# A change to a kernel

A Trainium2 kernel in Tile for eight cores. Each change is traced through the code before it is run; then its result is given, and at the end why.

## The inputs

From the reference program:

~~~python
kernel_name = 'mk_decoder_postln_d1_seqx_r8_e80d7c'
~~~

The reference program's inputs, by name, type and shape, before any split over the cores:

~~~text
x: bfloat16 [8, 256, 128]
ctx_1024: bfloat16 [8, 256, 128]
L0_attn_ln_scale: bfloat16 [128]
L0_attn_ln_bias: bfloat16 [128]
L0_attn_qkv_kernel: bfloat16 [128, 3, 1024]
L0_attn_out_kernel: bfloat16 [1024, 128]
L0_xattn_Wq: bfloat16 [128, 128]
L0_xattn_Wk: bfloat16 [128, 128]
L0_xattn_Wv: bfloat16 [128, 128]
L0_xattn_gru_wih: bfloat16 [384, 128]
L0_xattn_gru_whh: bfloat16 [384, 128]
L0_xattn_gru_bih: bfloat16 [384]
L0_xattn_gru_bhh: bfloat16 [384]
L0_xattn_slot_norm_w: bfloat16 [128]
L0_xattn_input_norm_w: bfloat16 [128]
L0_ffn_w_g: bfloat16 [128, 8]
L0_ffn_c_fc: bfloat16 [8, 128, 512]
L0_ffn_c_proj: bfloat16 [8, 512, 128]
~~~

## The kernel

This version passes the check below.

~~~python
from contextlib import ExitStack
import ml_dtypes
import numpy as np
from concourse import bass, mybir
from concourse.replica_groups import get_cc_xor_peer_info
BF = mybir.dt.bfloat16
F32 = mybir.dt.float32
FR = mybir.dt.float32r
U32 = mybir.dt.uint32
A = mybir.AluOpType
ACT = mybir.ActivationFunctionType
X = mybir.AxisListType.X
SH = ("core_a", "core_b", "hbm")
def input_shard_spec():
    return {"x": (None, SH, None), "ctx_1024": (SH, None, None)}
def _consts():
    q = np.arange(128)
    grp = (q % 32) // 8
    s = q % 8
    k = np.arange(32)
    ml = np.zeros((128, 128), np.float32)
    mr = np.zeros((128, 32), np.float32)
    for b in range(4):
        ml[b] = grp == b
        mr[b] = np.where(k // 8 == b, 0.0, -1e10)
    for a in range(8):
        ml[4 + a] = s == a
        mr[4 + a] = np.where(k % 8 <= a, 0.0, -1e10)
    mr = np.tile(np.repeat(mr, 8, axis=1), (1, 2))
    strict = (q[:, None] < q[None, :]).astype(np.float32)
    incl = (q[:, None] <= q[None, :]).astype(np.float32)
    brow = np.zeros((128, 128), np.float32)
    brow[:2] = 1.0
    e = np.zeros((128, 2), np.float32)
    e[0] = np.float32(ml_dtypes.bfloat16(1e-6))
    e[1] = np.float32(1e-6) - e[0]
    return np.concatenate([ml, mr, strict, incl, brow, e], axis=1).astype(ml_dtypes.bfloat16)
def kernel(tc, ins, outs):
    nc = tc.nc
    out = outs[0]
    V, S, G, T = nc.vector, nc.scalar, nc.gpsimd, nc.tensor
    i = {k.replace("L0_", ""): v for k, v in ins.items()}
    ctab = nc.inline_tensor(_consts(), name="ctab")
    with tc.sbuf_pool(name="w", bufs=1) as wp, ExitStack() as es:
        pools = ExitStack()
        es.enter_context(pools)
        pp = pools.enter_context(tc.psum_pool(name="ps", bufs=4))
        pd = pools.enter_context(tc.psum_pool(name="pd", bufs=2))
        def sb(shape, dt, name):
            return wp.tile(shape, dt, name=name)
        def ps(name, dt=F32):
            return pp.tile([128, 512 if dt == F32 else 1024], dt, name=name, tag="ps")
        def ps2(name):
            return pd.tile([128, 2, 512], F32, name=name, tag="pd")
        sched = tc.manual_schedule(engines={mybir.EngineType.PE, mybir.EngineType.Activation, mybir.EngineType.DVE, mybir.EngineType.Pool})
        sched.__enter__()
        ARS, LNEXP, EXP, GELU = "abs_reciprocal_sqrt_and_small", "natural_log_exp_and_others", "exp_and_others", "gelu_and_others"
        S.preload_act_table_set(ARS)
        epst = sb([128, 3], F32, "epst")
        for n, v in enumerate((1e-6, 1e-5, 64e-5)):
            V.memset(epst[:, n:n + 1], v)
        xs = sb([128, 2, 128], BF, "xs")
        nc.sync.dma_start(out=xs[:], in_=i["x"].rearrange("s (p t) d -> (s p) t d", t=2))
        cb = sb([128, 1026], BF, "cb")
        idn = sb([128, 128], BF, "idn")
        mL, mR = cb[:, 0:128], cb[:, 128:640]
        strict, incl, brow, epsr = cb[:, 640:768], cb[:, 768:896], cb[:, 896:1024], cb[:, 1024:1026]
        lnr = [sb([2, 128], BF, f"lnr{n}") for n in range(2)]
        lnv = sb([128, 4], F32, "lnv")
        def lnload(n, e=G):
            nm = ["attn_ln_scale", "attn_ln_bias", "xattn_slot_norm_w", "xattn_input_norm_w"][n]
            e.dma_start(out=lnr[n // 2][n % 2:n % 2 + 1, :], in_=i[nm].rearrange("(o p) -> o p", o=1))
        lnload(0)
        lnload(1, nc.sync)
        wqkv = sb([128, 3, 1024], BF, "wqkv")
        for n in range(3):
            if n == 2:
                nc.sync.dma_start(out=cb[:], in_=ctab[:, :])
            nc.sync.dma_start(out=wqkv[:, n], in_=i["attn_qkv_kernel"][:, n])
        ctx = sb([128, 2, 128], BF, "ctx")
        nc.sync.dma_start(out=ctx[:], in_=i["ctx_1024"].rearrange("o (p t) d -> (o p) t d", t=2))
        wo = sb([128, 8, 128], BF, "wo")
        nc.sync.dma_start(out=wo[:], in_=i["attn_out_kernel"].rearrange("(t p) d -> p t d", p=128))
        wi = sb([128, 6, 128], BF, "wi")
        nc.sync.dma_start(out=wi[:, 0:3], in_=i["xattn_gru_wih"].rearrange("(t p) d -> p t d", p=128))
        nc.sync.dma_start(out=wi[:, 3:6], in_=i["xattn_gru_whh"].rearrange("(t p) d -> p t d", p=128))
        fc = sb([128, 8, 512], BF, "fc")
        pj = sb([128, 8, 4, 128], BF, "pj")
        def ffn_load(h):
            S.dma_start(out=fc[:, 4 * h:4 * h + 4], in_=i["ffn_c_fc"][4 * h:4 * h + 4].rearrange("e d h -> d e h"))
            S.dma_start(out=pj[:, 4 * h:4 * h + 4].rearrange("p e t d -> p (e t) d"),
                        in_=i["ffn_c_proj"][4 * h:4 * h + 4].rearrange("e (t p) d -> p (e t) d", p=128))
        mhalf = sb([128, 2], F32, "mhalf")
        V.memset(mhalf[:], -0.5)
        V.memset(idn[:], 1.0)
        ones = sb([128, 512], BF, "ones")
        V.memset(ones[:], 1.0)
        brs = sb([1, 384], BF, "brs")
        bh = sb([128, 384], BF, "bh")
        V.memset(bh[:], 0.0)
        stepf = sb([8, 8], BF, "stepf")
        V.memset(stepf[:], 1.0)
        g = sb([128, 8, 2, 128], BF, "g")
        rhs2 = sb([8, 16], BF, "rhs2")
        V.memset(rhs2[:], 0.0)
        vw = sb([128, 2, 386], BF, "vw")
        V.memset(vw[:, :, 0:2], 1.0)
        pid = nc.vector.partition_id()
        G.affine_select(out=idn[:], in_=idn[:], pattern=[[1, 128]], compare_op=A.is_equal, fill=0.0, base=0, channel_multiplier=-1)
        iot = sb([128, 8], F32, "iot")
        G.iota(iot[:], pattern=[[1, 8]], base=0, channel_multiplier=0, allow_small_or_imprecise_dtypes=True)
        G.affine_select(out=stepf[:], in_=stepf[:], pattern=[[1, 8]], compare_op=A.is_gt, fill=0.0, base=0, channel_multiplier=-1)
        w3 = sb([128, 3, 128], BF, "w3")
        wg = sb([128, 8], BF, "wg")
        class LN:
            def __init__(self, src, name, eps, outt, lnexp=False):
                self.__dict__.update(src=src, name=name, eps=eps, outt=outt, lnexp=lnexp)
            def alloc(self):
                self.st = [sb([128, 6], F32, f"{self.name}st{t}") for t in range(2)]
                self.mv = sb([128, 2, 2], F32, f"{self.name}mv")
                self.ve = sb([128, 2], F32, f"{self.name}ve")
                self.r = sb([128, 2], F32, f"{self.name}r")
            def st1(self, t):
                V.bn_stats(out=self.st[t][:], in_=self.src[:, t])
            def ag(self, t):
                V.bn_aggr(out=self.mv[:, t], in_=self.st[t][:])
            def rstd(self):
                var = self.mv[:, :, 1]
                if self.lnexp:
                    S.activation(self.ve[:], var, ACT.Ln, bias=self.eps)
                    S.activation(self.r[:], self.ve[:], ACT.Exp, scale=-0.5)
                else:
                    S.activation(self.r[:], var, ACT.Abs_reciprocal_sqrt, bias=self.eps)
            def stats2(self):
                self.alloc()
                for f in (self.st1, self.ag):
                    for t in range(2):
                        f(t)
                self.rstd()
            def apply(self, t):
                V.tensor_scalar(self.outt[:, t], self.src[:, t], self.mv[:, t, 0:1], self.r[:, t:t + 1], op0=A.subtract, op1=A.mult)
        L = [ps2(f"L{hf}") for hf in range(2)]
        def heat(n, dst, c=512):
            for _ in range(n):
                T.matmul(dst[:, 0:c], lhsT=ones[:, 0:128], rhs=ones[:, 0:c], start=True, stop=True)
        heat(6, ps("warm"))
        xn = sb([128, 2, 128], BF, "xn")
        plv = ps("plv", BF)
        xT = sb([128, 2, 16, 8], BF, "xT")
        ln = LN(xs, "l0", epst[:, 0:1], xn)
        ln.stats2()
        S.preload_act_table_set(LNEXP)
        T.transpose(plv[:, 0:2], lnr[0][:], idn[0:2, 0:2])
        pv_ = []
        for t in range(2):
            ln.apply(t)
            p = ps(f"pxT{t}", BF)
            T.transpose(p[:, 0:128], xn[:, t], idn[:])
            pv_.append(p[:, 0:128].rearrange("p (s j) -> p j s", s=8))
        V.tensor_copy(lnv[:, 0:2], plv[:, 0:2])
        heat(2, L[0][:, 0])
        V.tensor_scalar(xT[:, 0], pv_[0], lnv[:, 0:1], lnv[:, 1:2], op0=A.mult, op1=A.add)
        S.activation(xT[:, 1], pv_[1], ACT.Identity, scale=lnv[:, 0:1], bias=lnv[:, 1:2])
        idr = sb([128, 128], FR, "idr")
        V.tensor_copy(idr[:], idn[:])
        epsf = sb([128, 2], F32, "epsf")
        V.tensor_copy(epsf[:], epsr)
        lnload(2)
        lnload(3)
        for n, nm in enumerate(["Wq", "Wk", "Wv"]):
            G.dma_start(out=w3[:, n], in_=i["xattn_" + nm][:, :])
        bih, bhh = i["xattn_gru_bih"], i["xattn_gru_bhh"]
        G.dma_start(out=brs[0:1, 0:384], in_=bih.rearrange("(o p) -> o p", o=1))
        G.dma_start(out=bh[0:1, :], in_=bhh.rearrange("(o p) -> o p", o=1))
        G.dma_start(out=wg[:], in_=i["ffn_w_g"][:, :])
        x1 = sb([128, 2, 128], BF, "x1")
        cnt_all = sb([8, 16], BF, "cnt_all")
        cnt = sb([1, 16], BF, "cnt")
        G.memset(g[:], 0.0)
        before = sb([8, 1], BF, "before")
        cc = es.enter_context(tc.collective(replica_groups=[list(range(8))], shared_outs=[x1[:], cnt_all[:], g[:]], sems=3))
        r1, r2, r3 = cc.sems
        xTf = xT[:].rearrange("p t j s -> p (t j s)")
        qT = sb([128, 8, 256], BF, "qT")
        kTa = sb([128, 8, 256], BF, "kTa")
        va = sb([128, 2, 1024], BF, "va")
        E = sb([128, 2, 2, 32, 8], BF, "E")
        En = sb([128, 2, 2, 32, 8], BF, "En")
        PT = sb([128, 2, 2, 8, 32], BF, "PT")
        nm = sb([128, 2, 2, 8], BF, "nm")
        sm = sb([128, 2, 2, 8], F32, "sm")
        rs = sb([128, 2, 2, 8], BF, "rs")
        def proj1(w, n, eng):
            p = ps("pqk")
            for m in range(2):
                T.matmul(p[:, m * 256:m * 256 + 256], lhsT=wqkv[:, w, (2 * n + m) * 128:(2 * n + m) * 128 + 128], rhs=xTf, start=True, stop=True)
            d = (qT, kTa)[w][:, 2 * n:2 * n + 2].rearrange("p a b -> p (a b)")
            if eng == "a":
                S.copy(d, p[:])
            else:
                V.tensor_copy(d, p[:])
        def linit(hf):
            for par in range(2):
                T.matmul(L[hf][:, par, 0:256], lhsT=mL, rhs=mR[:, 0:256], start=True, stop=False, skip_group_check=True)
        def proj_v(t, n):
            p = ps("pv")
            T.matmul(p[:], lhsT=xTf[:, t * 128:t * 128 + 128], rhs=wqkv[:, 2, n * 512:n * 512 + 512], start=True, stop=True)
            S.copy(va[:, t, n * 512:n * 512 + 512], p[:])
        def logits(hf):
            for h4 in range(4):
                for t in range(2):
                    for gq in range(4):
                        for par in range(2):
                            c = t * 128 + gq * 32
                            o = L[hf][32 * gq:32 * gq + 32, par, 0:256].rearrange("p (k u) -> p u k", u=8)
                            T.matmul(o[:, t * 4 + h4], lhsT=qT[64 * par:64 * par + 64, hf * 4 + h4, c:c + 32],
                                     rhs=kTa[64 * par:64 * par + 64, hf * 4 + h4, c:c + 32], start=False, stop=False,
                                     skip_group_check=True, tile_position=(64 * par, 32 * gq))
        def mx(hf):
            Lh = L[hf][:, :, 0:256]
            V.tensor_reduce(out=nm[:, hf], in_=Lh.rearrange("p a (k u) -> p a u k", u=8), axis=X, op=A.max, negate=True)
        def sub(hf):
            Lh = L[hf][:, :, 0:256]
            for par in range(2):
                T.matmul(Lh[:, par].rearrange("p (k u) -> p k u", u=8), lhsT=idn[:],
                         rhs=nm[:, hf, par].unsqueeze(1).to_broadcast([128, 32, 8]), start=False, stop=True, skip_group_check=True)
        def ex(hf):
            S.activation(E[:, hf].rearrange("p a k u -> p a (k u)"), L[hf][:, :, 0:256], ACT.Exp, scale=0.125)
        def nsum(hf):
            V.tensor_reduce(out=sm[:, hf], in_=E[:, hf].rearrange("p a k u -> p a u k"), axis=X, op=A.add)
        def norm(hf):
            with nc.allow_low_precision(reason="softmax weights are rounded to bf16"):
                V.reciprocal(rs[:, hf], sm[:, hf])
            for par in range(2):
                V.tensor_tensor(En[:, hf, par], E[:, hf, par], rs[:, hf, par].unsqueeze(1).to_broadcast([128, 32, 8]), op=A.mult)
            V.transpose(PT[:, hf].rearrange("p a u q -> p (a u) q"), En[:, hf].rearrange("p a k u -> p a u k"))
        cms = sb([128, 2], F32, "cms")
        cme = sb([128, 2], F32, "cme")
        cjunk = sb([128, 128], BF, "cjunk")
        ctn = sb([128, 2, 128], BF, "ctn")
        cr = sb([128, 2], F32, "cr")
        proj1(0, 0, "a")
        proj1(1, 0, "v")
        proj1(0, 1, "v")
        proj1(1, 1, "a")
        linit(0)
        proj1(0, 2, "a")
        for t in range(2):
            S.activation(cjunk[:], ctx[:, t], ACT.Square, scale=128 ** -0.5, accum_out=cms[:, t:t + 1])
        G.tensor_scalar(cme[:], cms[:], 1e-6, None, op0=A.add)
        G.tensor_tensor(cr[:], cme[:], mhalf[:], op=A.pow)
        for t in range(2):
            G.tensor_scalar(ctn[:, t], ctx[:, t], cr[:, t:t + 1], None, op0=A.mult)
        logits(0)
        mx(0)
        proj1(1, 2, "v")
        proj1(0, 3, "a")
        proj1(1, 3, "v")
        sub(0)
        ex(0)
        linit(1)
        proj_v(0, 0)
        ffn_load(0)
        logits(1)
        nsum(0)
        mx(1)
        proj_v(0, 1)
        proj_v(1, 0)
        sub(1)
        norm(0)
        ex(1)
        proj_v(1, 1)
        ffn_load(1)
        nsum(1)
        norm(1)
        pre = pd.tile([128, 2, 1024], BF, name="pre", tag="pd")
        for n in range(6):
            T.transpose(pre[:, 0, n * 128:n * 128 + 128], wi[:, n], idn[:])
        for t in range(2):
            T.transpose(pre[:, 1, t * 128:t * 128 + 128], ctn[:, t], idn[:])
        T.transpose(pre[:, 1, 256:258], lnr[1][:], idn[0:2, 0:2])
        wT = sb([128, 768], BF, "wT")
        S.copy(wT[:], pre[:, 0, 0:768])
        C = [ps(f"C{gq}") for gq in range(4)]
        cT = sb([128, 2, 2, 4, 8, 16], BF, "cT")
        def av(hf):
            for t in range(2):
                for h4 in range(4):
                    for par in range(2):
                        for gq in range(4):
                            o = ((hf * 2 + t) * 4 + h4) * 32
                            h = 2 * (hf * 4 + h4) + par
                            T.matmul(C[gq][64 * par:64 * par + 64, o:o + 32], lhsT=va[32 * gq:32 * gq + 32, t, h * 64:h * 64 + 64],
                                     rhs=PT[32 * gq:32 * gq + 32, hf, par, t * 4 + h4], start=True, stop=True,
                                     skip_group_check=True, tile_position=(32 * gq, 64 * par))
            for gq in range(4):
                d = cT[:, hf, :, :, :, 4 * gq:4 * gq + 4].rearrange("p t h s j -> p (t h) j s")
                sr = C[gq][:, hf * 256:hf * 256 + 256].rearrange("p (h j s) -> p h j s", h=8, j=4)
                if gq % 2 and hf == 1:
                    V.tensor_copy(d, sr)
                else:
                    S.copy(d, sr)
        av(0)
        pA = pd.tile([128, 2, 512], F32, name="pA", tag="pd")
        heat(1, pA[:, 1])
        T.matmul(pA[:, 0, 0:128], lhsT=w3[:, 1], rhs=w3[:, 0], start=True, stop=True)
        T.matmul(pA[:, 0, 128:512], lhsT=w3[:, 2], rhs=wT[:, 0:384], start=True, stop=True)
        heat(3, pA[:, 1])
        av(1)
        heat(1, pA[:, 1])
        AB = sb([128, 512], BF, "AB")
        S.copy(AB[:], pA[:, 0])
        V.tensor_copy(lnv[:, 2:4], pre[:, 1, 256:258])
        V.tensor_scalar(lnv[:, 2:3], lnv[:, 2:3], float(128 ** -0.5), None, op0=A.mult)
        pnT = sb([128, 256], BF, "pnT")
        S.activation(pnT[:], pre[:, 1, 0:256], ACT.Copy, scale=lnv[:, 3:4])
        y1 = sb([128, 2, 128], F32, "y1")
        x1s = sb([128, 2, 128], BF, "x1s")
        ln = LN(y1, "l1", epst[:, 1:2], x1s, lnexp=True)
        for t in range(2):
            p = ps("po")
            for hf in range(2):
                for h4 in range(4):
                    T.matmul(p[:, 0:128], lhsT=cT[:, hf, t, h4].rearrange("p s j -> p (s j)"), rhs=wo[:, hf * 4 + h4], start=hf + h4 == 0, stop=hf + h4 == 4)
            V.tensor_tensor(y1[:, t], p[:, 0:128], xs[:, t], op=A.add)
        ln.alloc()
        for f in (ln.st1, ln.ag):
            for t in range(2):
                f(t)
        pK = pd.tile([128, 2, 512], F32, name="pK", tag="pd")
        T.matmul(pK[:, 0, 0:256], lhsT=AB[:, 0:128], rhs=pnT[:], start=True, stop=True)
        kT = sb([128, 256], BF, "kT")
        S.activation(kT[:], pK[:, 0, 0:256], ACT.Copy, scale=lnv[:, 2:3])
        ln.rstd()
        S.preload_act_table_set(EXP)
        pvw = pd.tile([128, 2, 512], F32, name="pvw", tag="pd")
        for t in range(2):
            T.matmul(pvw[:, t, 0:384], lhsT=ones[0:1, 0:128], rhs=brs[0:1, 0:384], start=True, stop=False)
            T.matmul(pvw[:, t, 0:384], lhsT=pnT[:, t * 128:t * 128 + 128], rhs=AB[:, 128:512], start=False, stop=True)
        T.matmul(pK[:, 1, 0:384], lhsT=ones[0:1, 0:128], rhs=brs[0:1, 0:384], start=True, stop=True)
        heat(5, ps("hx"))
        ln.apply(0)
        ln.apply(1)
        n1 = cc.remote_dma_broadcast_einops(x1[:].rearrange("p t d -> p (t d)"), x1s[:].rearrange("p t d -> p (t d)"),
                                            remote_sem=r1, rearrange="R (S p) f -> S (R p) f")
        for t in range(2):
            S.copy(vw[:, t, 2:258], pvw[:, t, 0:256])
            S.activation(vw[:, t, 258:386], pvw[:, t, 256:384], ACT.Copy, scale=2.0)
        epsb = sb([128, 386], BF, "epsb")
        V.tensor_copy(epsb[:, 0:2], epsr)
        V.tensor_scalar(epsb[:, 2:258], pK[:, 1, 0:256], epsf[:, 0:1], None, op0=A.mult)
        V.tensor_scalar(epsb[:, 258:386], pK[:, 1, 256:384], epsf[:, 0:1], 2.0, op0=A.mult, op1=A.mult)
        V.tensor_copy(before[:], stepf[:, bass.ds(pid, 1)])
        pools.close()
        pp = pools.enter_context(tc.psum_pool(name="pt", bufs=7))
        wb = pools.enter_context(tc.psum_pool(name="pw", bufs=1))
        warm = wb.tile([128, 512], F32, name="warm2", tag="pw")
        cc.wait_inc(r1, n1, acquire=[x1[:]])
        h = [x1[:, t] for t in range(2)]
        junk = sb([128, 128], BF, "junk")
        y2 = sb([128, 2, 128], F32, "y2")
        x2 = sb([128, 2, 128], BF, "x2")
        ln = LN(y2, "l2", epst[:, 2:3], x2)
        ln.alloc()
        bhs = [bh] + [sb([128, 384], BF, f"bhs{k}") for k in range(2)]
        ms, r, ph = {}, {}, {}
        def rms(it, t):
            if t == 0:
                ms[it] = sb([128, 2], F32, f"ms{it}")
                r[it] = sb([128, 2], FR, f"r{it}")
            V.tensor_tensor_reduce(junk[:], h[t], h[t], 1.0 / 128, 1e-6 * 4 ** it, A.mult, A.add, ms[it][:, t:t + 1])
            G.tensor_tensor(r[it][:, t:t + 1], ms[it][:, t:t + 1], mhalf[:, 0:1], op=A.pow)
        def tr(it, t):
            if t == 0:
                ph[it] = [ps(f"phT{k}", BF) for k in range(2)]
            T.transpose(ph[it][t][:, 0:128], h[t], idn[:])
        for t in range(2):
            rms(0, t)
            tr(0, t)
        x18 = sb([128, 2, 128], F32, "x18")
        for k in range(2):
            G.tensor_tensor(bhs[k + 1][:], bhs[k][:], bhs[k][:], op=A.add)
        for it in range(3):
            n_ = f"i{it}"
            hT = sb([128, 256], BF, n_ + "hT")
            psc = [ps(f"psc{mt}") for mt in range(2)]
            for t in range(2):
                S.copy(hT[:, t * 128:t * 128 + 128], ph[it][t][:, 0:128])
                for mt in range(2):
                    T.matmul(psc[mt][:, t * 128:t * 128 + 128], lhsT=kT[:, mt * 128:mt * 128 + 128], rhs=hT[:, t * 128:t * 128 + 128], start=True, stop=True, skip_group_check=True)
                if t == 0:
                    heat(1, warm, 256)
            sc = sb([128, 512], F32, n_ + "sc")
            for mt in range(2):
                S.copy(sc[:, mt * 256:mt * 256 + 256], psc[mt][:, 0:256])
            prb = ps("prb")
            gh = sb([128, 2, 384], F32, n_ + "gh")
            pgh = [ps(f"pgh{t}") for t in range(2)]
            def ghm(t, a):
                if a == 0:
                    T.matmul(pgh[t][:, 0:384], lhsT=brow, rhs=bhs[it][:], start=True, stop=False, skip_group_check=True)
                else:
                    T.matmul(pgh[t][:, 0:384], lhsT=hT[:, t * 128:t * 128 + 128], rhs=wT[:, 384:768], start=False, stop=True, skip_group_check=True)
            ghm(0, 0)
            for t in range(2):
                T.matmul(prb[:, t * 128:t * 128 + 128], lhsT=r[it][:, t:t + 1].to_broadcast([128, 128]), rhs=idr[:], start=True, stop=True)
            ghm(0, 1)
            ghm(1, 0)
            ghm(1, 1)
            Em = sb([128, 2, 256], BF, n_ + "Em")
            zm = sb([128, 2], F32, n_ + "zm")
            rz = sb([128, 2], F32, n_ + "rz")
            Ep = sb([128, 2, 256], BF, n_ + "Ep")
            pg = [ps(f"pg{t}") for t in range(2)]
            for mt in range(2):
                mxt = sb([128, 2], F32, f"{n_}mx{mt}")
                ss = psc[mt][:, 0:256]
                V.tensor_tensor_reduce(ss, sc[:, mt * 256:mt * 256 + 256], prb[:, 0:256], 1.0, -3.0e38, A.mult, A.max, mxt[:, 0:1])
                V.tensor_scalar(mxt[:, 1:2], mxt[:, 0:1], -1.0, None, op0=A.mult)
                S.activation(Em[:, mt], ss, ACT.Exp, bias=mxt[:, 1:2], accum_out=zm[:, mt:mt + 1])
            for t in range(2):
                S.activation(gh[:, t], pgh[t][:, 0:384], ACT.Copy, scale=0.5 ** it)
            for mt in range(2):
                V.reciprocal(rz[:, mt:mt + 1], zm[:, mt:mt + 1])
                V.tensor_scalar(Ep[:, mt], Em[:, mt], rz[:, mt:mt + 1], None, op0=A.mult)
            for t in range(2):
                T.matmul(pg[t][:, 2:386], lhsT=brow, rhs=epsb[:, 2:386], start=True, stop=False, skip_group_check=True)
            heat(1, warm)
            for t in range(2):
                T.matmul(prb[:, 256 + t:257 + t], lhsT=brow, rhs=epsb[:, 0:1], start=t == 0, stop=False, skip_group_check=True)
            for mt in range(2):
                for t in range(2):
                    T.matmul(prb[:, 256 + t:257 + t], lhsT=Ep[:, mt, t * 128:t * 128 + 128], rhs=vw[:, mt, 0:1], start=False, stop=mt == 1, skip_group_check=True)
                for t in range(2):
                    T.matmul(pg[t][:, 2:386], lhsT=Ep[:, mt, t * 128:t * 128 + 128], rhs=vw[:, mt, 2:386], start=False, stop=mt == 1, skip_group_check=True)
            heat(8, warm)
            hn_ = [sb([128, 128], BF, f"{n_}h{t}") for t in range(2)]
            def two(c, dt, nm):
                return [sb([128, c], dt, f"{n_}{nm}{t}") for t in range(2)]
            tz, P, nn, om, nw, tzh = two(256, BF, "tz"), two(128, F32, "P"), two(128, BF, "nn"), two(128, BF, "om"), two(128, BF, "nw"), two(128, BF, "tzh")
            zh = two(128, BF if it < 2 else F32, "zh")
            de2 = sb([128, 2], F32, n_ + "de")
            de = [de2[:, t:t + 1] for t in range(2)]
            k2 = 2.0 ** it
            base = h
            if it == 2:
                S.activation(x18[:], x1[:], ACT.Copy, scale=8.0)
                for t in range(2):
                    G.tensor_tensor(x18[:, t], x18[:, t], h[t], op=A.add)
                base = [x18[:, t] for t in range(2)]
            V.reciprocal(de2[:], prb[:, 256:258])
            for t in range(2):
                V.scalar_tensor_tensor(pg[t][:, 2:258], pg[t][:, 2:258], de[t], gh[:, t, 0:256], op0=A.mult, op1=A.add)
                S.activation(tz[t][:], pg[t][:, 2:258], ACT.Tanh, scale=0.5)
                G.tensor_tensor(tzh[t][:], tz[t][:, 128:256], h[t], op=A.mult)
                G.tensor_tensor(zh[t][:], tzh[t][:], base[t], op=A.add)
            for t in range(2):
                V.scalar_tensor_tensor(P[t][:], tz[t][:, 0:128], 1.0, gh[:, t, 256:384], op0=A.add, op1=A.mult)
                V.tensor_scalar(om[t][:], tz[t][:, 128:256], -k2, k2, op0=A.mult, op1=A.add)
                V.scalar_tensor_tensor(pg[t][:, 258:386], pg[t][:, 258:386], de[t], P[t][:], op0=A.mult, op1=A.add)
                S.activation(nn[t][:], pg[t][:, 258:386], ACT.Tanh, scale=0.5)
            if it < 2:
                h = [hn_[t][:] for t in range(2)]
                V.tensor_tensor(nw[0][:], nn[0][:], om[0][:], op=A.mult)
                V.tensor_tensor(hn_[0][:], nw[0][:], zh[0][:], op=A.add)
                V.tensor_tensor(nw[1][:], nn[1][:], om[1][:], op=A.mult)
                tr(it + 1, 0)
                heat(1, warm, 256)
                rms(it + 1, 0)
                V.tensor_tensor(hn_[1][:], nw[1][:], zh[1][:], op=A.add)
                tr(it + 1, 1)
                rms(it + 1, 1)
            else:
                for t in range(2):
                    V.tensor_tensor(nw[t][:], nn[t][:], om[t][:], op=A.mult)
                    V.tensor_tensor(y2[:, t], nw[t][:], zh[t][:], op=A.add)
                    if t:
                        ln.ag(0)
                    else:
                        ln.st1(0)
                ln.st1(1)
                ln.ag(1)
                S.preload_act_table_set(ARS)
                ln.rstd()
                S.preload_act_table_set(GELU)
                for _ in range(5):
                    T.matmul(warm[:], lhsT=nw[1][:], rhs=ones[:], start=True, stop=True)
        for t in range(2):
            ln.apply(t)
        pools.close()
        pd_ = pools.enter_context(tc.psum_pool(name="pdn", bufs=4))
        pu_ = pools.enter_context(tc.psum_pool(name="pup", bufs=4))
        def psd(name, dt=F32):
            return pd_.tile([128, 512 if dt == F32 else 1024], dt, name=name, tag="pd")
        def psu(name):
            return pu_.tile([128, 512], F32, name=name, tag="pu")
        x2T = sb([128, 256], BF, "x2T")
        for t in range(2):
            p = psd(f"px2{t}", BF)
            T.transpose(p[:, 0:128], x2[:, t], idn[:])
            V.tensor_copy(x2T[:, t * 128:t * 128 + 128], p[:, 0:128])
        pl = psd("plog")
        for t in range(2):
            T.matmul(pl[:, t * 8:t * 8 + 8], lhsT=x2T[:, t * 128:t * 128 + 128], rhs=wg[:], start=True, stop=True)
        hTs = {}
        def up(e):
            hT = hTs[e] = sb([128, 4, 256], BF, f"hT{e}")
            for q in range(2):
                p = psu("pfc")
                for m in range(2):
                    T.matmul(p[:, m * 256:m * 256 + 256], lhsT=fc[:, e, (2 * q + m) * 128:(2 * q + m) * 128 + 128], rhs=x2T[:], start=True, stop=True)
                S.activation(hT[:, 2 * q:2 * q + 2].rearrange("p a b -> p (a b)"), p[:], ACT.Gelu)
        def down(e):
            po = psd("ppj")
            for q2 in range(2):
                for t in range(2):
                    for q in (2 * q2, 2 * q2 + 1):
                        T.matmul(po[:, t * 128:t * 128 + 128], lhsT=hTs[e][:, q, t * 128:t * 128 + 128], rhs=pj[:, e, q],
                                 start=q == 0 and t == 0, stop=q == 3, skip_group_check=True)
            return po
        lg = sb([128, 2, 8], F32, "lg")
        V.tensor_copy(lg[:].rearrange("p t e -> p (t e)"), pl[:, 0:16])
        msk = sb([128, 2, 16], BF, "msk")
        pr = sb([128, 2, 2], F32, "pr")
        top = sb([128, 2, 8], F32, "top")
        ix = sb([128, 2, 8], U32, "ix")
        ixf = sb([128, 2, 2], F32, "ixf")
        df = sb([128, 2, 2], F32, "df")
        for t in range(2):
            V.max(out=top[:, t], in_=lg[:, t])
        for t in range(2):
            V.max_index(out=ix[:, t], in_max=top[:, t], in_values=lg[:, t])
        V.tensor_tensor(df[:, :, 0], top[:, :, 0], top[:, :, 1], op=A.subtract)
        V.tensor_copy(ixf[:], ix[:, :, 0:2])
        for t in range(2):
            for c in range(2):
                V.tensor_scalar(msk[:, t, c * 8:c * 8 + 8], iot[:], ixf[:, t, c:c + 1], None, op0=A.is_equal)
        up(0)
        S.activation(df[:, :, 1], df[:, :, 0], ACT.Tanh, scale=0.5)
        up(1)
        up(2)
        pcn = psd("pcn")
        for t in range(2):
            T.matmul(pcn[0:1, 0:16], lhsT=ones[:, 0:1], rhs=msk[:, t], start=t == 0, stop=t == 1)
        V.tensor_copy(cnt[:], pcn[0:1, 0:16])
        n2 = cc.remote_dma_broadcast_einops(cnt_all[:], cnt[:], remote_sem=r2, repeat="R p f -> S (R p) f")
        V.tensor_scalar(pr[:, :, 0], df[:, :, 1], 0.5, 0.5, op0=A.mult, op1=A.add)
        V.tensor_scalar(pr[:, :, 1], df[:, :, 1], -0.5, 0.5, op0=A.mult, op1=A.add)
        pos = {}
        pos[0] = down(0)
        up(3)
        pos[1] = down(1)
        cc.wait_inc(r2, n2, acquire=[cnt_all[:]])
        V.tensor_copy(rhs2[:, 8:16], cnt_all[:, 0:8])
        wts = sb([128, 2, 8], F32, "wts")
        prk = psd("prk")
        for t in range(2):
            o = prk[:, t * 16:t * 16 + 16]
            T.matmul(o, lhsT=strict if t == 0 else incl, rhs=msk[:, 0], start=True, stop=False, skip_group_check=True)
            T.matmul(o, lhsT=strict, rhs=msk[:, 1], start=False, stop=False, skip_group_check=True)
            T.matmul(o, lhsT=before[:, 0:1].to_broadcast([8, 128]), rhs=cnt_all[:], start=False, stop=False, skip_group_check=True)
            T.matmul(o, lhsT=ones[0:8, 0:128], rhs=rhs2[:], start=False, stop=True, skip_group_check=True)
        up(4)
        keep = sb([128, 2, 16], BF, "keep")
        kw = sb([128, 2, 8], F32, "kw")
        for t in range(2):
            V.scalar_tensor_tensor(keep[:, t], prk[:, t * 16:t * 16 + 16], 640.0, msk[:, t], op0=A.is_lt, op1=A.mult)
        for t in range(2):
            V.tensor_scalar(kw[:, t], keep[:, t, 0:8], pr[:, t, 0:1], None, op0=A.mult)
        for t in range(2):
            V.scalar_tensor_tensor(wts[:, t], keep[:, t, 8:16], pr[:, t, 1:2], kw[:, t], op0=A.mult, op1=A.add)
        acc = [x2]
        y = sb([128, 2, 128], BF, "y")
        na = [sb([128, 2, 128], F32, f"acc{e}") for e in range(8)]
        ln = LN(na[7], "l3", epst[:, 1:2], y)
        for e in range(8):
            if e >= 2:
                if 4 < e + 2 < 8:
                    up(e + 2)
                pos[e] = down(e)
            for t in range(2):
                V.scalar_tensor_tensor(na[e][:, t], pos[e][:, t * 128:t * 128 + 128], wts[:, t, e:e + 1], acc[-1][:, t], op0=A.mult, op1=A.add)
            acc.append(na[e])
        S.preload_act_table_set(ARS)
        ln.stats2()
        for t in range(2):
            ln.apply(t)
        S.copy(g[:, 0], y[:])
        sched.__exit__(None, None, None)
        for arm in tc.SwitchCoreId([mybir.EngineType.Pool], n=128):
            me_ = arm.logical % 8
            if me_ == 0:
                tot = sum(bin(get_cc_xor_peer_info(arm.logical + k, k).peer_dma_mask).count("1") for k in range(1, 8))
                cc.wait_inc(r3, tot, acquire=[g[:]])
            else:
                pi = get_cc_xor_peer_info(arm.logical, me_)
                cc.remote_dma(g[:, me_], y[:], remote_sem=r3, pid=pi.peer_pid, routing_id=pi.peer_routing_id, dma_engine_mask=pi.peer_dma_mask)
        es.close()
        for q, e in enumerate([nc.sync, S]):
            e.dma_start(out=out[q * 4:q * 4 + 4].rearrange("b (p q) d -> p b (q d)", q=2),
                        in_=g[:, q * 4:q * 4 + 4].rearrange("p b t d -> p b (t d)"))
~~~

## The check

Each version is built for the chip and then run in the instruction-level simulator with its race detector on. The run must end, and the outputs must be finite and agree with the reference within bounds. A version can fail by a data race, a semaphore race, a deadlock, NaN or inf, wrong values, a read of memory that it has not written, or a refusal by the build. The simulator fills memory that was never written with NaN and refuses most reads of bytes that still belong to an earlier tile. Tile gives a tile its slot at its first write; tiles of one tag take their slots in the order in which the code first writes them, while other ready work may be reordered; a deadlock over slots is found when the kernel is built.

## Change 1, to the kernel above

~~~diff
--- before.py
+++ after.py
@@ -27,14 +27,14 @@
         ml[4 + a] = s == a
         mr[4 + a] = np.where(k % 8 <= a, 0.0, -1e10)
     mr = np.tile(np.repeat(mr, 8, axis=1), (1, 2))
-    strict = (q[:, None] < q[None, :]).astype(np.float32)
-    incl = (q[:, None] <= q[None, :]).astype(np.float32)
+    key = 2 * (q % 64) + q // 64
+    strict = (key[:, None] < key[None, :]).astype(np.float32)
     brow = np.zeros((128, 128), np.float32)
     brow[:2] = 1.0
     e = np.zeros((128, 2), np.float32)
     e[0] = np.float32(ml_dtypes.bfloat16(1e-6))
     e[1] = np.float32(1e-6) - e[0]
-    return np.concatenate([ml, mr, strict, incl, brow, e], axis=1).astype(ml_dtypes.bfloat16)
+    return np.concatenate([ml, mr, strict, brow, e], axis=1).astype(ml_dtypes.bfloat16)
 def kernel(tc, ins, outs):
     nc = tc.nc
     out = outs[0]
@@ -61,10 +61,10 @@
             V.memset(epst[:, n:n + 1], v)
         xs = sb([128, 2, 128], BF, "xs")
         nc.sync.dma_start(out=xs[:], in_=i["x"].rearrange("s (p t) d -> (s p) t d", t=2))
-        cb = sb([128, 1026], BF, "cb")
+        cb = sb([128, 898], BF, "cb")
         idn = sb([128, 128], BF, "idn")
         mL, mR = cb[:, 0:128], cb[:, 128:640]
-        strict, incl, brow, epsr = cb[:, 640:768], cb[:, 768:896], cb[:, 896:1024], cb[:, 1024:1026]
+        strict, brow, epsr = cb[:, 640:768], cb[:, 768:896], cb[:, 896:898]
         lnr = [sb([2, 128], BF, f"lnr{n}") for n in range(2)]
         lnv = sb([128, 4], F32, "lnv")
         def lnload(n, e=G):
@@ -100,7 +100,8 @@
         V.memset(bh[:], 0.0)
         stepf = sb([8, 8], BF, "stepf")
         V.memset(stepf[:], 1.0)
-        g = sb([128, 8, 2, 128], BF, "g")
+        gA = sb([128, 8, 128], BF, "gA")
+        gB = sb([64, 8, 256], BF, "gB")
         rhs2 = sb([8, 16], BF, "rhs2")
         V.memset(rhs2[:], 0.0)
         vw = sb([128, 2, 386], BF, "vw")
@@ -176,10 +177,10 @@
         x1 = sb([128, 2, 128], BF, "x1")
         cnt_all = sb([8, 16], BF, "cnt_all")
         cnt = sb([1, 16], BF, "cnt")
-        G.memset(g[:], 0.0)
+        G.memset(gB[:], 0.0)
         before = sb([8, 1], BF, "before")
-        cc = es.enter_context(tc.collective(replica_groups=[list(range(8))], shared_outs=[x1[:], cnt_all[:], g[:]], sems=3))
-        r1, r2, r3 = cc.sems
+        cc = es.enter_context(tc.collective(replica_groups=[list(range(8))], shared_outs=[x1[:], cnt_all[:], gA[:], gB[:]], sems=4))
+        r1, r2, r3, r4 = cc.sems
         xTf = xT[:].rearrange("p t j s -> p (t j s)")
         qT = sb([128, 8, 256], BF, "qT")
         kTa = sb([128, 8, 256], BF, "kTa")
@@ -494,32 +495,35 @@
             return pd_.tile([128, 512 if dt == F32 else 1024], dt, name=name, tag="pd")
         def psu(name):
             return pu_.tile([128, 512], F32, name=name, tag="pu")
-        x2T = sb([128, 256], BF, "x2T")
-        for t in range(2):
-            p = psd(f"px2{t}", BF)
+        x2T = sb([128, 2, 2, 64], BF, "x2T")
+        px = []
+        for t in range(2):
+            p = pu_.tile([128, 1024], BF, name=f"px2{t}", tag="pu")
             T.transpose(p[:, 0:128], x2[:, t], idn[:])
-            V.tensor_copy(x2T[:, t * 128:t * 128 + 128], p[:, 0:128])
-        pl = psd("plog")
-        for t in range(2):
-            T.matmul(pl[:, t * 8:t * 8 + 8], lhsT=x2T[:, t * 128:t * 128 + 128], rhs=wg[:], start=True, stop=True)
-        hTs = {}
-        def up(e):
-            hT = hTs[e] = sb([128, 4, 256], BF, f"hT{e}")
-            for q in range(2):
-                p = psu("pfc")
-                for m in range(2):
-                    T.matmul(p[:, m * 256:m * 256 + 256], lhsT=fc[:, e, (2 * q + m) * 128:(2 * q + m) * 128 + 128], rhs=x2T[:], start=True, stop=True)
-                S.activation(hT[:, 2 * q:2 * q + 2].rearrange("p a b -> p (a b)"), p[:], ACT.Gelu)
-        def down(e):
-            po = psd("ppj")
-            for q2 in range(2):
-                for t in range(2):
-                    for q in (2 * q2, 2 * q2 + 1):
-                        T.matmul(po[:, t * 128:t * 128 + 128], lhsT=hTs[e][:, q, t * 128:t * 128 + 128], rhs=pj[:, e, q],
-                                 start=q == 0 and t == 0, stop=q == 3, skip_group_check=True)
-            return po
+            V.tensor_copy(x2T[:, :, t], p[:, 0:128].rearrange("d (h p) -> d h p", h=2))
+        xh = [x2T[:, H].rearrange("d t p -> d (t p)") for H in range(2)]
+        pgt = psd("pgt")
+        for H in range(2):
+            T.matmul(pgt[:, H * 8:H * 8 + 8], lhsT=xh[H], rhs=wg[:], start=True, stop=True)
+        units = [(e, H) for H in range(2) for e in range(8)]
+        hTs, pos = {}, {}
+        def up(k):
+            e, H = units[k]
+            hT = hTs[k] = sb([128, 4, 128], BF, f"hT{k}")
+            p = psu("pfc")
+            for m in range(4):
+                T.matmul(p[:, m * 128:m * 128 + 128], lhsT=fc[:, e, m * 128:m * 128 + 128], rhs=xh[H], start=True, stop=True)
+            S.activation(hT[:].rearrange("p a b -> p (a b)"), p[:], ACT.Gelu)
+        def down(k):
+            e, H = units[k]
+            if k % 2 == 0:
+                pos[k] = psd("ppj")
+            po = pos[k] = pos[k - k % 2]
+            o = po[:, (k % 2) * 128:(k % 2) * 128 + 128]
+            for q in range(4):
+                T.matmul(o, lhsT=hTs[k][:, q], rhs=pj[:, e, q], start=q == 0, stop=q == 3, skip_group_check=True)
         lg = sb([128, 2, 8], F32, "lg")
-        V.tensor_copy(lg[:].rearrange("p t e -> p (t e)"), pl[:, 0:16])
+        V.tensor_copy(lg[:].rearrange("p t e -> p (t e)"), pgt[:, 0:16])
         msk = sb([128, 2, 16], BF, "msk")
         pr = sb([128, 2, 2], F32, "pr")
         top = sb([128, 2, 8], F32, "top")
@@ -536,66 +540,97 @@
             for c in range(2):
                 V.tensor_scalar(msk[:, t, c * 8:c * 8 + 8], iot[:], ixf[:, t, c:c + 1], None, op0=A.is_equal)
         up(0)
+        up(1)
         S.activation(df[:, :, 1], df[:, :, 0], ACT.Tanh, scale=0.5)
-        up(1)
         up(2)
-        pcn = psd("pcn")
-        for t in range(2):
-            T.matmul(pcn[0:1, 0:16], lhsT=ones[:, 0:1], rhs=msk[:, t], start=t == 0, stop=t == 1)
-        V.tensor_copy(cnt[:], pcn[0:1, 0:16])
+        up(3)
+        down(0)
+        for t in range(2):
+            T.matmul(pgt[0:1, 16:32], lhsT=ones[:, 0:1], rhs=msk[:, t], start=t == 0, stop=t == 1)
+        up(4)
+        down(1)
+        V.tensor_copy(cnt[:], pgt[0:1, 16:32])
         n2 = cc.remote_dma_broadcast_einops(cnt_all[:], cnt[:], remote_sem=r2, repeat="R p f -> S (R p) f")
         V.tensor_scalar(pr[:, :, 0], df[:, :, 1], 0.5, 0.5, op0=A.mult, op1=A.add)
         V.tensor_scalar(pr[:, :, 1], df[:, :, 1], -0.5, 0.5, op0=A.mult, op1=A.add)
-        pos = {}
-        pos[0] = down(0)
-        up(3)
-        pos[1] = down(1)
+        up(5)
+        pxm = pu_.tile([128, 1024], BF, name="pxm", tag="pu")
+        for H in range(2):
+            T.transpose(pxm[:, H * 128:H * 128 + 128], xh[H], idn[:])
+        xm = sb([128, 2, 128], BF, "xm")
+        V.tensor_copy(xm[:].rearrange("p t d -> p (t d)"), pxm[:, 0:256])
+        down(2)
+        up(6)
+        down(3)
+        up(7)
+        down(4)
         cc.wait_inc(r2, n2, acquire=[cnt_all[:]])
         V.tensor_copy(rhs2[:, 8:16], cnt_all[:, 0:8])
         wts = sb([128, 2, 8], F32, "wts")
-        prk = psd("prk")
-        for t in range(2):
-            o = prk[:, t * 16:t * 16 + 16]
-            T.matmul(o, lhsT=strict if t == 0 else incl, rhs=msk[:, 0], start=True, stop=False, skip_group_check=True)
-            T.matmul(o, lhsT=strict, rhs=msk[:, 1], start=False, stop=False, skip_group_check=True)
+        for H in range(2):
+            o = pgt[:, 32 + H * 16:48 + H * 16]
+            if H == 1:
+                T.matmul(o, lhsT=ones[:, 0:128], rhs=msk[:, 0], start=True, stop=False, skip_group_check=True)
+            T.matmul(o, lhsT=strict, rhs=msk[:, H], start=H == 0, stop=False, skip_group_check=True)
             T.matmul(o, lhsT=before[:, 0:1].to_broadcast([8, 128]), rhs=cnt_all[:], start=False, stop=False, skip_group_check=True)
             T.matmul(o, lhsT=ones[0:8, 0:128], rhs=rhs2[:], start=False, stop=True, skip_group_check=True)
-        up(4)
+        up(8)
+        down(5)
         keep = sb([128, 2, 16], BF, "keep")
         kw = sb([128, 2, 8], F32, "kw")
         for t in range(2):
-            V.scalar_tensor_tensor(keep[:, t], prk[:, t * 16:t * 16 + 16], 640.0, msk[:, t], op0=A.is_lt, op1=A.mult)
+            V.scalar_tensor_tensor(keep[:, t], pgt[:, 32 + t * 16:48 + t * 16], 640.0, msk[:, t], op0=A.is_lt, op1=A.mult)
         for t in range(2):
             V.tensor_scalar(kw[:, t], keep[:, t, 0:8], pr[:, t, 0:1], None, op0=A.mult)
         for t in range(2):
             V.scalar_tensor_tensor(wts[:, t], keep[:, t, 8:16], pr[:, t, 1:2], kw[:, t], op0=A.mult, op1=A.add)
-        acc = [x2]
         y = sb([128, 2, 128], BF, "y")
         na = [sb([128, 2, 128], F32, f"acc{e}") for e in range(8)]
+        def add(k):
+            e, H = units[k]
+            V.scalar_tensor_tensor(na[e][:, H], pos[k][:, (k % 2) * 128:(k % 2) * 128 + 128], wts[:, H, e:e + 1],
+                                   (na[e - 1] if e else xm)[:, H], op0=A.mult, op1=A.add)
         ln = LN(na[7], "l3", epst[:, 1:2], y)
-        for e in range(8):
-            if e >= 2:
-                if 4 < e + 2 < 8:
-                    up(e + 2)
-                pos[e] = down(e)
-            for t in range(2):
-                V.scalar_tensor_tensor(na[e][:, t], pos[e][:, t * 128:t * 128 + 128], wts[:, t, e:e + 1], acc[-1][:, t], op0=A.mult, op1=A.add)
-            acc.append(na[e])
-        S.preload_act_table_set(ARS)
-        ln.stats2()
-        for t in range(2):
-            ln.apply(t)
-        S.copy(g[:, 0], y[:])
+        ln.alloc()
+        after = {6: [], 7: [0, 1], 9: [2, 8, 3], 11: [9, 4, 10, 5], 13: [11, 6, 12, 7]}
+        for k in range(6, 16):
+            if k + 3 < 16:
+                up(k + 3)
+            if k == 15:
+                S.preload_act_table_set(ARS)
+            down(k)
+            for j in after.get(k, []):
+                add(j)
+            if k == 13:
+                ln.st1(0)
+                ln.ag(0)
+                V.tensor_scalar_add(ln.ve[:, 0:1], ln.mv[:, 0, 1:2], 1e-5)
+                G.tensor_tensor(ln.r[:, 0:1], ln.ve[:, 0:1], mhalf[:, 0:1], op=A.pow)
+        add(13)
+        ln.apply(0)
+        n4 = cc.remote_dma_broadcast_einops(gA[:], y[:, 0], remote_sem=r4, repeat="R p f -> S p R f")
+        add(14)
+        add(15)
+        ln.st1(1)
+        ln.ag(1)
+        S.activation(ln.r[:, 1:2], ln.mv[:, 1, 1:2], ACT.Abs_reciprocal_sqrt, bias=ln.eps)
+        ln.apply(1)
+        cc.wait_inc(r4, n4, acquire=[gA[:]])
+        for t in range(2):
+            nc.sync.dma_start(out=out[:, 0:128].rearrange("b (p t) d -> t p b d", t=2)[t], in_=gA[t * 64:t * 64 + 64])
         sched.__exit__(None, None, None)
         for arm in tc.SwitchCoreId([mybir.EngineType.Pool], n=128):
             me_ = arm.logical % 8
             if me_ == 0:
-                tot = sum(bin(get_cc_xor_peer_info(arm.logical + k, k).peer_dma_mask).count("1") for k in range(1, 8))
-                cc.wait_inc(r3, tot, acquire=[g[:]])
+                tot = 2 * sum(bin(get_cc_xor_peer_info(arm.logical + k, k).peer_dma_mask).count("1") for k in range(1, 8))
+                cc.wait_inc(r3, tot, acquire=[gB[:]])
             else:
                 pi = get_cc_xor_peer_info(arm.logical, me_)
-                cc.remote_dma(g[:, me_], y[:], remote_sem=r3, pid=pi.peer_pid, routing_id=pi.peer_routing_id, dma_engine_mask=pi.peer_dma_mask)
+                for t in range(2):
+                    cc.remote_dma(gB[:, me_, t * 128:t * 128 + 128], y[t * 64:t * 64 + 64, 1], remote_sem=r3, pid=pi.peer_pid,
+                                  routing_id=pi.peer_routing_id, dma_engine_mask=pi.peer_dma_mask)
         es.close()
-        for q, e in enumerate([nc.sync, S]):
-            e.dma_start(out=out[q * 4:q * 4 + 4].rearrange("b (p q) d -> p b (q d)", q=2),
-                        in_=g[:, q * 4:q * 4 + 4].rearrange("p b t d -> p b (t d)"))
+        outB = out[:, 128:256].rearrange("b (p t) d -> p b t d", t=2)
+        for t in range(2):
+            S.dma_start(out=outB[:, 0, t], in_=y[t * 64:t * 64 + 64, 1])
+        nc.sync.dma_start(out=outB[:, 1:8].rearrange("p b t d -> p b (t d)"), in_=gB[:, 1:8])
~~~

### Trace

1. Hunks in order.
- `_consts`: `incl` goes, `strict` is built from `key`.
- `cb` narrows to 898 columns, with new slices.
- `g` becomes `gA` [128,8,128] and `gB` [64,8,256]. Only `gB` is memset. The collective lists both and takes four semaphores.
- FFN front: `x2T` [128,2,2,64], halves `xh[H]`, tile `pgt` (tag pd), `px2*` and `pxm` on tag pu, and 16 units.
- Middle: gate counts and ranks move into `pgt` columns 16:32 and 32:64; `xm` replaces `x2` as residual.
- Tail: `add(k)`, a split layer norm, broadcast on r4 into `gA`, two remote DMAs per sending core into `gB` on r3, and new output DMAs.

2. Constant table. The widths are 128 + 512 + 128 + 128 + 2 = 898, since `mr` is 32*8*2 = 512. The slices 640:768, 768:896 and 896:898 match the concatenation order. No later line names `incl`.

3. Token order. Partition p and slot t of `x2` hold token 2p+t. The copy `x2T[:, :, t]` takes [128,2,64] from `p[:, 0:128]` viewed as `d h p`, so half H and index p is partition 64H+p. `xh[H]` flattens (t p), so row r = 64t+p is token 128H+2p+t. The key `2 * (q % 64) + q // 64` is 2p+t. Row 64 has key 1, after row 0 (key 0) and before row 1 (key 2), as tokens require.

4. Ranks. For H=0, `strict` against `msk[:, 0]` with start=True counts earlier tokens of the half. For H=1, `ones` against `msk[:, 0]` starts and counts all 128 earlier tokens, then `strict` with `start=H == 0`, here False, adds its own half. Previous cores come from `before` against `cnt_all`; `rhs2` adds all eight cores' `cnt_all[:, 0:8]` to columns 8:16, as formerly. The ranks therefore match token order.

5. Does sharing the `pgt` bank break accumulation? The Trainium skill's PSUM page says first_mm clears the bank's written bits in the quadrants written, not the data, so only an open group would suffer. Logits are single matmuls. The count group is two consecutive PE matmuls (t=0 start, t=1 stop). Rank group H=0 ends before H=1 starts. No group is interrupted, and columns 0:16, 16:32, 32:48 and 48:64 are disjoint.

6. The same question for paired `down`: even k uses columns 0:128 through four matmuls, then odd k starts at 128:256 after the even group has stopped. Even data survives. `pfc` uses four complete one-matmul groups, 512 fp32 columns in all, exactly one bank. VectorE reads against PE writes in these banks are tracked by tile dependencies.

7. Can the four pd slots deadlock? First writes: `pgt`, pair 0/1, pair 2/3, pair 4/5 fill them. Pair 6/7 is first written at k=6 and needs a release. `pgt` is last read by the `keep` lines, which precede the loop and depend on ranks already issued. It takes that slot. At k=7, `add(0)` and `add(1)` release pair 0/1, and k=8 takes it. At k=9 adds 2, 8, 3 release 2/3 for k=10. At k=11 adds 9, 4, 10, 5 release 4/5 and 8/9 for k=12. At k=13 adds 11, 6, 12, 7 release 6/7 and 10/11, before k=14. Every release precedes its need in code order.

8. pu tag: `px20`, `px21`, eight or more `pfc`, and `pxm` rotate through four slots. Each is drained by one copy or Gelu issued next to it. `up(5)` precedes `pxm`, whose VectorE copy follows at once. The Tanh waits on `df`, whose VectorE inputs need only `pgt` logits. No cycle. The two pools total eight banks.

9. Unit order. Before the loop, `up` runs 0..8 and `down` 0..5. In the loop k=6 issues `up(9)` and k=12 issues `up(15)`; `down(k)` always follows its `up(k)`. Adds for H=0 run 0,1,2,3,4,5,6,7 and for H=1 run 8,9,10,11,12,13,14,15, so `na[e - 1]` is written first each time. `xm`, from a transpose of `xh[H]` (exact bf16 movement), supplies e=0 in the same (t p) row order as `wts[:, H]`.

10. Is any layer-norm value missing? `ln.alloc()` precedes use. `add(7)` closes the H=0 chain at k=13, then `st1(0)`, `ag(0)`, `ve` = var + 1e-5, and GpSimd pow with `mhalf` -0.5 on SBUF operands. H=1 uses `Abs_reciprocal_sqrt` with bias 1e-5 after all Gelus; the last `up` was at k=12, the table preload at k=15. Each column of `r` is written before its own `apply`.

11. `gA` has no memset: is it filled? Each core broadcasts `y[:, 0]` with `"R p f -> S p R f"`, so rank R fills `gA[:, R]` on every core, eight 256-byte blocks per partition. `cc.wait_inc(r4, n4, acquire=[gA[:]])` comes after each core's own send, so no core withholds what another waits for. The output DMAs read `gA` after the acquire. The helper's body is not printed; its use with a free-axis R rests on the equation alone.

12. Does `ln.apply(1)` race with the r4 send? It writes `y[:, 1]`, bytes 256:512 per partition; the send reads 0:256. Disjoint.

13. `gB`: sender me_ writes `gB[:, me_, 0:128]` from rows 0:64 and 128:256 from rows 64:128, 64 by 128 each side. Each DMA adds its mask's popcount, so seven senders with two DMAs give 2 × the old sum, which `tot` states. Only the full total satisfies the wait, so shared r3 cannot let core 0 through early. The zeroing memset precedes the collective's entry. Slot 0 is unused, because `outB[:, 0, t]` reads `y`.

14. Output coverage: tokens 0:128 of all b from `gA`, tokens 128:256 of b=0 from `y`, of b=1..7 from `gB` with column t*128+d. Regions are disjoint and complete on core 0. Other cores read zeros in `gB`, never unwritten bytes.

15. SBUF: 16 `hT` of 1 KiB equal the former eight of 2 KiB; `gA` and `gB` add 2 KiB over `g`, `xm` 512 bytes. Growth is small.

16. Nothing found fails. The riskiest new access is the free-axis broadcast into unmemset `gA`, closed by `cc.wait_inc(r4, n4, acquire=[gA[:]])`; the slot reuse at k=6 is closed by the `keep` reads. The forecast is a pass, with residual doubt in the unprinted collective helper.

Verdict before the run: it passes the check (chance of passing: 80 in 100).

### Result

The version passed the check.

## Why change 1 passed

A near version read memory that it had not written, or went out of bounds:

~~~text
concourse.bass_interp.WorkerFailure: Worker process crashed during simulation: 2 (exit code 1), 3 (exit code 1), 4 (exit code 1), 5 (exit code 1), 7 (exit code 1), 8 (exit code 1)
Worker 2 raised RuntimeError: Attempt to read data for sbuf tensor gB_144 (id: 25) accessed memory that's uninitialized
(The other workers' errors are in this exception's `raised`, and on stderr.)
~~~

From that version to this one:

~~~diff
--- before.py
+++ after.py
@@ -178,4 +178,5 @@
         cnt_all = sb([8, 16], BF, "cnt_all")
         cnt = sb([1, 16], BF, "cnt")
+        G.memset(gB[:], 0.0)
         before = sb([8, 1], BF, "before")
         cc = es.enter_context(tc.collective(replica_groups=[list(range(8))], shared_outs=[x1[:], cnt_all[:], gA[:], gB[:]], sems=4))
~~~

The place most easily broken is `gB` on the seven cores that receive nothing into it. Only the arm `me_ == 0` announces a count on r3 with `acquire=[gB[:]]`; the other arms only send. Yet every core runs the last line, `nc.sync.dma_start(out=outB[:, 1:8]..., in_=gB[:, 1:8])`, after the join. Without an initial value those cores would read bytes that nobody wrote. `G.memset(gB[:], 0.0)`, placed before the collective, supplies zeros.

The near version differs by that one line. Its message names `gB_144` as uninitialized on worker 2, and workers 2, 3, 4, 5, 7 and 8 crashed; which core each worker simulates is not printed, but on core 0 the seven senders fill `gB[:, 1:8]` before the read, so the reader is a core that receives nothing into `gB`. The deciding rule, that memory must be written before it is read, comes from the check's statement and the message.

`gA` needs no such line: each core receives all eight blocks from `"R p f -> S p R f"`, and the output DMAs that read `gA` wait for r4's count because `gA[:]` is in `acquire=`. On core 0 the `gB` read waits for the full `tot`.

On a chip. No chip run of this version is shown, and a pass in the simulator leaves that open.

The trace in hindsight. The forecast was right. Step 14 decided it with "Other cores read zeros in `gB`, never unwritten bytes", resting on the memset that step 13 placed before the collective; step 16 ranked `gA` as riskiest, while the near run points at `gB`. Step 9 holds: before the loop `up` runs 0..8 and `down` 0..5, k=6 issues `up(9)` and k=12 issues `up(15)`. Step 8's "eight or more `pfc`" is loose but true: sixteen. Recounted: 898 columns, four pd slots, 2 KiB growth of `gA` plus `gB` over `g` (2 + 4 against 4 KiB). Step 11 left the helper's body open; the pass settles it for the simulator only.

To carry over. When a buffer is filled remotely on one core only but read after the join by all, check that every other core has written it, here by a memset before the collective.
